# A change to a kernel

A Trainium2 kernel in Tile. Each change is traced through the code before it is run; then its result is given, and at the end why.

## The inputs

The reference program's inputs, by name, type and shape:

~~~text
x: float32 [1250, 512]
src: int32 [21250]
dst: int32 [21250]
edge_attr_64: float32 [21250, 64]
L0_gnn_Wq: float32 [512, 2048]
L0_gnn_bq: float32 [2048]
L0_gnn_Wk: float32 [512, 2048]
L0_gnn_bk: float32 [2048]
L0_gnn_Wv: float32 [512, 2048]
L0_gnn_bv: float32 [2048]
L0_gnn_Wskip: float32 [512, 2048]
L0_gnn_bskip: float32 [2048]
L0_gnn_Wlin: float32 [2048, 512]
L0_gnn_blin: float32 [512]
L0_gnn_gamma: float32 [512]
L0_gnn_beta: float32 [512]
L0_ffn_gate_w: float32 [4, 512]
L0_ffn_thr_w: float32 [1, 512]
L0_ffn_fc1_w: float32 [4, 512, 512]
L0_ffn_lora_A: float32 [4, 512, 16]
L0_ffn_lora_B: float32 [4, 16, 512]
L0_ffn_fc2_w: float32 [4, 512, 512]
L1_gnn_u: float32 [1, 16]
L1_gnn_W1: float32 [576, 1024]
L1_gnn_b1: float32 [1024]
L1_gnn_W2: float32 [1024, 512]
L1_gnn_b2: float32 [512]
L1_ffn_Wq: float32 [512, 512]
L1_ffn_bq: float32 [512]
L1_ffn_Wk: float32 [512, 512]
L1_ffn_bk: float32 [512]
L1_ffn_Wv: float32 [512, 512]
L1_ffn_bv: float32 [512]
L1_ffn_Wo: float32 [512, 512]
L1_ffn_bo: float32 [512]
L1_ffn_g1: float32 [512]
L1_ffn_beta1: float32 [512]
L1_ffn_g2: float32 [512]
L1_ffn_beta2: float32 [512]
L1_ffn_Wg: float32 [512, 8]
L1_ffn_bg: float32 [8]
L1_ffn_W1: float32 [8, 512, 256]
L1_ffn_b1: float32 [8, 256]
L1_ffn_W2: float32 [8, 256, 512]
L1_ffn_b2: float32 [8, 512]
~~~

## The kernel

This version passes the check below. Parts that the changes do not touch are left out, as marked.

~~~python
import math
from contextlib import ExitStack
import concourse.bass as bass
import concourse.tile as tile
from concourse import mybir
from concourse._compat import with_exitstack
from concourse.bass import ds
from concourse.masks import make_identity
F32 = mybir.dt.float32
F16 = mybir.dt.float16
I32 = mybir.dt.int32
AF = mybir.ActivationFunctionType
OP = mybir.AluOpType
AX = mybir.AxisListType
PSUM = bass.MemoryType.PSUM
DRAM = bass.MemoryType.DRAM
P = 128
N = 1250
D = 512
NB = 10
NP = NB * P
LAST = N - (NB - 1) * P
E = 21250
EA = 64
EP, EC = 125, 170
WR = 16
NW = NP // WR
WC = 3
WP = 112
WE = WC * WP
ER = -(-(WE + 31) // 32)
NG = NW // 2
AWIN = [8 * WE // P] * 9 + [-(-7 * WE // P)]
# ... lines 34 to 36 left out
EPS = 1e-5
SA = 4.0
SW = 32.0
SP = 4096.0
NSL = [(0, 417), (417, 417), (834, 416)]
def rows_of(b):
    return LAST if b == NB - 1 else P
class Ctx:
    pass
@with_exitstack
def body(ctx: ExitStack, tc: tile.TileContext, A, out, dbg=None):
    nc = tc.nc
    dbg = dbg or {}
    g = Ctx()
    consts = ctx.enter_context(tc.tile_pool(name="consts", bufs=1))
    dram = ctx.enter_context(tc.tile_pool(name="dram", bufs=1, space=DRAM))
    psum_es = ctx.enter_context(ExitStack())
    psum = psum_es.enter_context(tc.tile_pool(name="psum", bufs=2, space=PSUM))
    small = ctx.enter_context(tc.tile_pool(name="small", bufs=4))
    def bank(tag, name):
        return psum.tile([P, 512], F32, name=name, tag=tag, bufs=2)
    def split(hi, lo, src, scale):
        first = nc.scalar.activation(hi, src, AF.Copy, scale=float(scale))
        nc.vector.scalar_tensor_tensor(lo, src, float(scale), hi, op0=OP.mult, op1=OP.subtract)
        return first
    chains = {}
    def chain(key, ins):
        if key in chains:
            tc.add_manual_dep(ins.ins, chains[key].ins.name, mybir.DependencyInfo(
                mybir.DependencyClass.NoSync, mybir.DependencyReason.DATA), reason=key)
        chains[key] = ins
        return ins
    def split_bias(hi, lo, src, bias):
        nc.scalar.activation(hi, src, AF.Identity, bias=bias)
        nc.vector.scalar_tensor_tensor(lo, src, bias, hi, op0=OP.add, op1=OP.subtract)
    def split_relu(hi, lo, src):
        nc.scalar.activation(hi, src, AF.Relu)
        nc.vector.scalar_tensor_tensor(lo, src, 0.0, hi, op0=OP.max, op1=OP.subtract)
    def mm3(ps, lh, ll, rh, rl, start, stop):
        nc.tensor.matmul(ps, lh, rh, start=start, stop=False)
        nc.tensor.matmul(ps, lh, rl, start=False, stop=False)
        nc.tensor.matmul(ps, ll, rh, start=False, stop=stop)
    minus_half = consts.tile([P, 1], F32)
    nc.vector.memset(minus_half, -0.5)
    def ln_stats(src, eps, tag, n=P):
        st = small.tile([P, 6], F32, name="st", tag=tag + "st")
        nc.vector.bn_stats(st[:n], src)
        mv = small.tile([P, 2], F32, name="mv", tag=tag + "mv")
        nc.vector.bn_aggr(mv[:n], st[:n])
        ve = small.tile([P, 1], F32, name="ve", tag=tag + "ve")
        nc.vector.tensor_scalar(ve[:n], mv[:n, 1:2], float(eps), None, op0=OP.add)
        rs = small.tile([P, 1], F32, name="rs", tag=tag + "rs")
        nc.gpsimd.tensor_tensor(rs[:n], ve[:n], minus_half[:n], op=OP.pow)
        return mv[:n, 0:1], rs[:n]
    def layernorm(dst, src, eps, tag, n=P):
        mu, rs = ln_stats(src, eps, tag, n)
        nc.vector.tensor_scalar(dst, src, mu, rs, op0=OP.subtract, op1=OP.mult)
    def norm_affine(dst, src, gamma, add, eps, tag, n=P):
        mu, rs = ln_stats(src, eps, tag, n)
        nc.vector.scalar_tensor_tensor(dst, src, mu, gamma, op0=OP.subtract, op1=OP.mult)
        nc.vector.scalar_tensor_tensor(dst, dst, rs, add, op0=OP.mult, op1=OP.add)
    def row_bcast(pool, name, src, n):
        t = pool.tile([P, n], F32, name=name)
        nc.sync.dma_start(t, bass.AP(tensor=src.tensor, offset=src.offset, ap=[[0, P], [1, n]]))
        return t
    ident = consts.tile([P, P], F16)
    make_identity(nc, ident)
    onesf = consts.tile([P, 1], F32)
    nc.vector.memset(onesf, 1.0)
    xr = dram.tile([NP, 2 * D], F16, name="xr")
    ud = dram.tile([NP, 4], F32, name="ud")
    Ls = dram.tile([NP, N], F32, name="Ls")
    Gs = dram.tile([NP, 2 * EA + 1], F32, name="Gs")
    skd = dram.tile([NP, D], F32, name="skd")
    xbd = dram.tile([NP, D], F32, name="xbd")
    xad = dram.tile([NP, D], F32, name="xad")
    ghd = dram.tile([NP, P], F16, name="ghd")
# ... lines 114 to 128 stand in the diff
        nc.vector.tensor_copy(thc, thi[:, 1, 0:1])
        df = cp.tile([EP, EC + 1], F16, name="df")
# ... lines 131 to 140 stand in the diff
        hot = cp.tile([EP, NW], F16, name="hot")
# ... lines 142 to 163 stand in the diff
        nc.vector.scalar_tensor_tensor(st[:, :NW], pw[0:1, :NW], float(EC), ge, op0=OP.mult, op1=OP.subtract)
        nc.vector.tensor_scalar(st[:, :NW], st[:, :NW], 0.0, None, op0=OP.max)
        nc.vector.memset(st[:, NW:], float(E))
        over = cp.tile([1, NW], F32, name="over")
        nc.vector.tensor_tensor(over, st[:, 1:], st[:, :NW], op=OP.subtract)
        nc.vector.tensor_scalar(over, over, float(WE), None, op0=OP.is_gt)
# ... lines 170 to 179 stand in the diff
            nc.vector.tensor_scalar(ix[:, j:j + 1], ix[:, 0:1], j, None, op0=OP.add)
        wi = cp.tile([NW, ER, 32, 2], I32, name="wi")
# ... lines 182 to 187 stand in the diff
            nc.vector.tensor_scalar(bit[:, q:q + 1], stc, 16 >> q, 4 - q, op0=OP.bitwise_and, op1=OP.arith_shift_right)
        nc.vector.tensor_copy(on[:, 0], bit)
        nc.vector.tensor_scalar(on[:, 1], bit, -1.0, 1.0, op0=OP.mult, op1=OP.add)
        n = ER * 32
        cur, nxt, keep = (cp.tile([NW, 2, n], F16, name=m) for m in ("wcur", "wnxt", "wkeep"))
        nc.vector.tensor_copy(cur, wi.rearrange("w r e k -> w k (r e)"))
        for q in range(5):
            m, sh = n - (16 >> q), 16 >> q
            nc.vector.tensor_scalar(keep[:, :, :m], cur[:, :, :m], on[:, 1, q:q + 1], None, op0=OP.mult)
# ... lines 197 to 222 stand in the diff
            c = Ctx()
            c.IDX = one.tile([WP, WC, NW], I32, name="IDX")
            c.sta = one.tile([1, NB], I32, name="sta")
            c.badi = one.tile([1, 1], I32, name="badi")
            c.G = G
            c.W = [one.tile([P, 2, 4, D], F16, name=f"W{h}") for h in range(4)]
            c.sk = one.tile([P, 2, 4, D], F16, name="sk")
            c.TB = one.tile([P, 4, 4], F32, name="TB")
            c.brs = one.tile([4, 2, D], F16, name="brs")
            c.u = one.tile([P, 2, 4, 4], F16, name="u")
# ... lines 233 to 273 stand in the diff
                    nc.vector.tensor_copy(x.brl[:, :, 2 * v + k:2 * v + k + 1], bh[:, k, 2 + v, :, None])
            onesq = one.tile([P, P], F32, name="onesq")
            nc.vector.memset(onesq, 1.0)
            bb = one.tile([P, 4, 4], F32, name="bb")
            bs = one.tile([P, 4], F32, name="bs")
            nc.vector.tensor_tensor(bb.rearrange("p a b -> p (a b)"), bc[:, 0], bc[:, 1], op=OP.mult)
            nc.vector.tensor_reduce(bs, bb, axis=AX.X, op=OP.add)
# ... lines 281 to 392 stand in the diff
        nc.vector.reciprocal(cn, cn)
        sel = tmp.tile([P, 4], F16, name="sel")
        nc.vector.memset(sel, 1.0)
        for k in range(2):
            nc.vector.tensor_scalar(sel[:, k:k + 1], gsrc[:, 2 * EA:], 1.0, None, op0=OP.min)
        bb = slice(b * P, (b + 1) * P)
        nc.vector.tensor_tensor(gsrc[:, :EA], gsrc[:, :EA], gsrc[:, EA:2 * EA], op=OP.add)
        gh = tmp.tile([P, P], F16, name="gh")
        nc.scalar.activation(gh[:, :EA], gsrc[:, :EA], AF.Copy, scale=cn)
        nc.vector.scalar_tensor_tensor(gh[:, EA:], gsrc[:, :EA], cn, gh[:, :EA], op0=OP.mult, op1=OP.subtract)
        nc.sync.dma_start(ghd[bb, :], gh)
        return sel
    def turn_sel(tmp, sel):
        pt = psum.tile([4, P], F16, name="pt", tag="t")
        nc.tensor.transpose(pt, sel, ident)
        sT = tmp.tile([4, P], F16, name="sT")
        nc.vector.tensor_copy(sT, pt)
        return sT
    def biases(ps, sT, brs):
        nc.tensor.matmul(ps, sT, brs[:, 0], start=False, stop=False)
        nc.tensor.matmul(ps, sT, brs[:, 1], start=False, stop=True)
    EPA = EPS * (SA * SW) ** 2
    def sparse(es, x):
        G, W, TB, IDX = x.G, x.W, x.TB, x.IDX
        one = es.enter_context(tc.tile_pool(name="s1", bufs=1))
        s = Ctx()
        rid = one.tile([P, NG], F32, name="rid")
        U = one.tile([P, NG], F32, name="U")
        ph = one.tile([P, 2, WC, P], F16, name="sph")
        PTT = [one.tile([P, 2, WC, P], F16, name=f"ptt{i}") for i in range(2)]
        DB = [one.tile([P, WE], F16, name=f"db{i}") for i in range(3)]
        pe = one.tile([P, WE], F32, name="spe")
        XT = [one.tile([P, 2, WC, 8, WP], F16, name=f"xt{i}") for i in range(2)]
        TT = [one.tile([P, 2, 4, 8, WR, 4], F16, name="TT0")]
        xts = s.xts = [one.tile([P, 8, P], F16, name=f"xts{i}") for i in range(3)]
        XG = []
        def more(es):
            xp = es.enter_context(tc.tile_pool(name="sx", bufs=1))
            XG.extend(xp.tile([P, 2, WC, 2 * D], F16, name=f"xg{i}") for i in range(3))
            x.big = XG[:2]
        def tables():
            rid_i = one.tile([P, NG], I32, name="rid_i")
            pi = one.tile([P, 1], I32, name="pi")
            nc.gpsimd.iota(pi, pattern=[[1, 1]], base=0, channel_multiplier=1)
            pd = one.tile([P, 2], I32, name="pd")
            nc.vector.tensor_scalar(pd[:, 0:1], pi, 60, 2, op0=OP.bitwise_and, op1=OP.arith_shift_right)
            nc.vector.tensor_scalar(pd[:, 1:2], pi, 64, 2, op0=OP.bitwise_and, op1=OP.arith_shift_right)
            pdf = one.tile([P, 2], F32, name="pdf")
            nc.vector.tensor_copy(pdf, pd)
            nc.gpsimd.iota(rid_i, pattern=[[32, NG]], base=0, channel_multiplier=0)
            nc.vector.tensor_copy(rid, rid_i)
            nc.vector.tensor_scalar(rid, rid, pdf[:, 0:1], pdf[:, 1:2], op0=OP.add, op1=OP.add)
            uv = ud.rearrange("(g w d) h -> w (d h) g", w=2, d=WR)
            for w in range(2):
                nc.sync.dma_start(U[w * 64:w * 64 + 64], uv[w])
            nc.vector.memset(ph[:, :, :, WP:], 0.0)
        def load_dst(b, slot=None):
            nc.sync.dma_start_transpose(xts[b % 3 if slot is None else slot], xr[b * P:(b + 1) * P, :])
        def fetch_dst(g):
            nc.sync.dma_start(DB[g % 3], dwd[2 * g:2 * g + 2][:, None, :].to_broadcast([2, 64, WE]))
        def gather(g):
            for w in range(2):
                for c in range(WC):
                    q = 2 * g + w
                    nc.gpsimd.indirect_dma_start(out=XG[g % 4][:WP, w, c], out_offset=None, in_=xr[:, :],
                                                 in_offset=bass.IndirectOffsetOnAxis(ap=IDX[:, c, q:q + 1], axis=0))
        def turn(g):
            nc.sync.dma_start_transpose(XT[g % 2].rearrange("p w c k e -> p (w c k) e"), XG[g % 4][:WP].rearrange("p w c n -> p (w c n)"))
        def tnext(q):
            b, k = divmod(q, 4)
            if b >= NB:
                return
            xt, t = xts[b % 3], TT[b % 2]
            ps = bank("t", "pT")
            for m in range(4):
                h, j = divmod(4 * k + m, 4)
                for c in range(4):
                    mm3(ps[:, m * P:(m + 1) * P], G[h][:, 0, c, j * P:(j + 1) * P], G[h][:, 1, c, j * P:(j + 1) * P],
                        xt[:, c], xt[:, 4 + c], c == 0, c == 3)
            for m in range(4):
                h, j = divmod(4 * k + m, 4)
                src = ps[:, m * P:(m + 1) * P].rearrange("p (w d) -> p w d", d=WR)
                split_bias(t[:, 0, j, :, :, h], t[:, 1, j, :, :, h], src, TB[:, h, j:j + 1])
        def soft(g):
            t = TT[g // 4 % 2]
            ps = bank("S", "pS")
            for j in range(4):
                for a, k in ((0, 0), (0, 4), (1, 0)):
                    for w in range(2):
                        q = 2 * (g % 4) + w
                        nc.tensor.matmul(ps[w * 64:w * 64 + 64, :WE], t[:, a, j, q].rearrange("p d h -> p (d h)"),
                                         XT[g % 2][:, w, :, k + j], start=j == 0 and a == 0 and k == 0,
                                         stop=j == 3 and a == 1)
            nc.vector.tensor_scalar(pe, DB[g % 3], rid[:, g:g + 1], -BIG, op0=OP.not_equal, op1=OP.mult)
            mx = small.tile([P, 1], F32, name="mx")
            nc.vector.tensor_tensor_reduce(pe, ps[:, :WE], pe, op0=OP.add, op1=OP.max, scale=1.0, scalar=-BIG, accum_out=mx)
            nm = small.tile([P, 1], F32, name="nm")
            nc.vector.tensor_scalar(nm, mx, -SC, 1e20, op0=OP.mult, op1=OP.min)
            eb = small.tile([P, 1], F32, name="eb")
            uu = U[:, g:g + 1]
            nc.vector.tensor_scalar(eb, nm, uu, uu, op0=OP.subtract, op1=OP.add)
            den = small.tile([P, 1], F32, name="den")
            nc.scalar.activation(pe, pe, AF.Exp, bias=eb, scale=SC, accum_out=den)
            rc = small.tile([P, 1], F32, name="rc")
            nc.vector.tensor_scalar(den, den, 1e-30, 1.0 / SP, op0=OP.max, op1=OP.mult)
            nc.vector.reciprocal(rc, den)
            p2 = ph
            pv = pe.rearrange("p (c e) -> p c e", c=WC)
            nc.scalar.activation(p2[:, 0, :, :WP], pv, AF.Copy, scale=rc)
            nc.vector.scalar_tensor_tensor(p2[:, 1, :, :WP], pv, rc, p2[:, 0, :, :WP], op0=OP.mult, op1=OP.subtract)
        def turn_p(g):
            nc.sync.dma_start_transpose(PTT[g % 2].rearrange("p a c n -> p (a c) n"), ph.rearrange("p a c n -> p (a c n)"))
        def loop():
            with ExitStack() as es:
                one = es.enter_context(tc.tile_pool(name="l1", bufs=1))
                two = es.enter_context(tc.tile_pool(name="l2", bufs=2))
                es.enter_context(tc.manual_schedule())
                XG.append(one.tile([P, 2, WC, 2 * D], F16, name="xg3"))
                TT.append(one.tile([P, 2, 4, 8, WR, 4], F16, name="TT1"))
                ZT = [one.tile([P, 8, 4, P], F16, name=f"ZT{i}") for i in range(2)]
                ZR, PO, FIN, OUT = {}, {}, {}, {}
                gam = row_bcast(one, "gam", A["L0_gnn_gamma"], D)
                def zgroup(g):
                    pt = PTT[g % 2]
                    ps = bank("z", "pz")
                    for c in range(WC):
                        for a, k in ((0, 0), (0, 1), (1, 0)):
                            for w in range(2):
                                ww = slice(w * 64, w * 64 + 64)
                                nc.tensor.matmul(ps[ww], pt[:WP, a, c, ww], XG[g % 4][:WP, w, c, k * D:(k + 1) * D],
# ... lines 523 to 527 left out
                def skip(b, i):
                    if i == 0:
                        PO[b] = bank("fo", "po")
                    xt = xts[b % 3]
                    mm3(PO[b], xt[:, i], xt[:, 4 + i], x.sk[:, 0, i], x.sk[:, 1, i], i == 0, False)
# ... lines 533 to 552 left out
                at = one.tile([P, AC, 2 * EA + 1], F16, name="at")
                nc.vector.memset(at[:, :, 2 * EA:], 1.0)
                WI, WA, RV, GT, OD = {}, {}, {}, {}, {}
                def attr_load(q):
# ... lines 557 to 565 left out
                    src = A["edge_attr_64"][ds(RV[b], P * w), :].rearrange("(p c) e -> p c e", c=w)
# ... lines 567 to 634 left out
        s.more, s.tables, s.load_dst, s.fetch_dst, s.gather = more, tables, load_dst, fetch_dst, gather
        s.turn, s.tnext, s.soft, s.turn_p, s.loop = turn, tnext, soft, turn_p, loop
        return s
    def dense(x):
        with ExitStack() as es:
            fp = es.enter_context(tc.tile_pool(name="gen", bufs=2))
            cp = es.enter_context(tc.tile_pool(name="gen1", bufs=1))
# ... lines 642 to 688 left out
        with ExitStack() as es:
            one = es.enter_context(tc.tile_pool(name="q1", bufs=1))
            two = es.enter_context(tc.tile_pool(name="q2", bufs=2))
# ... lines 692 to 701 left out
            for h in range(4):
                for b in range(NB):
# ... lines 704 to 734 left out
                    pt = one.tile([P, 2, NB, P], F16, name="qPT")
# ... lines 736 to 765 left out
                    else:
                        xi = two.tile([P, D], F32, name="qx")
# ... lines 768 to 794 left out
    def load_w(pool, raws, name, src, nk, width, scale=SW, t=None, tag="rw"):
        if t is None:
            t = pool.tile([P, 2, nk, width], F16, name=name)
        step = max(1, 1024 // width)
# ... lines 799 to 827 left out
    def norm_T(b, pool):
        y = pool.tile([P, D], F32, name="yn")
        layernorm(y, xs[:, b], EPS, "n")
        yr = pool.tile([P, 2, D], F16, name="yr")
# ... lines 832 to 834 left out
    def stage_b(es, raws, f1):
        one = es.enter_context(tc.tile_pool(name="b1", bufs=1))
        two = es.enter_context(tc.tile_pool(name="b2", bufs=2))
        sm = es.enter_context(tc.tile_pool(name="bsm", bufs=4))
# ... lines 839 to 847 left out
        cf = one.tile([P, 2, D], F16, name="cf")
# ... lines 849 to 853 left out
        def gate(b):
# ... lines 855 to 874 left out
            ws = sm.tile([P, 2], F32, name="gws2")
# ... lines 876 to 881 left out
        for s in range(5):
            n0 = s * 256
            w2 = [gate(2 * s), gate(2 * s + 1)]
# ... lines 885 to 906 left out
            for o in range(2):
# ... lines 908 to 915 left out
                lh = sm.tile([P, P], F16, name="lh")
                split(lh[:, :64], lh[:, 64:], l2f, SA)
                pt = psum.tile([P, P], F16, name="ptl", tag="S")
# ... lines 919 to 925 left out
    def stage_c(es, raws, b2):
        one = es.enter_context(tc.tile_pool(name="c1", bufs=1, side="right"))
        two = es.enter_context(tc.tile_pool(name="c2", bufs=2, side="right"))
# ... lines 929 to 933 left out
        w1 = load_w(one, raws, "w1", A["L1_gnn_W1"], 4, 1024)
# ... lines 935 to 943 left out
        w2 = load_w(one, raws, "w2", A["L1_gnn_W2"], 8, D)
# ... lines 945 to 976 left out
    def values(vp, raws, wqk, vhl):
        v1 = vp
        wv = load_w(v1, raws, "Wv", A["L1_ffn_Wv"], 4, D)
# ... lines 980 to 986 left out
        for b in range(NB):
# ... lines 988 to 994 left out
            pr = ps.rearrange("p (h d) -> p h d", h=8)
            split(vhl[:, b, :, 0], vhl[:, b, :, 1], pr, 1.0 / SW)
    def attention(dl, wqk, bqk, vhl):
        with ExitStack() as es:
            qk = es.enter_context(tc.tile_pool(name="atqk", bufs=2, side="right"))
            big = es.enter_context(tc.tile_pool(name="atbig", bufs=5, side="right"))
            at = es.enter_context(tc.tile_pool(name="at1", bufs=1, side="right"))
            two = es.enter_context(tc.tile_pool(name="at2", bufs=2, side="right"))
            sm = es.enter_context(tc.tile_pool(name="dsm", bufs=4, side="right"))
# ... lines 1004 to 1008 left out
            QS, KD, PTD, CX, PE = {}, {}, {}, {}, {}
            scale = 0.125 / (SA * SW) ** 2
            hlp = dl.enter_context(tc.tile_pool(name="dhl", bufs=1))
            def proj(hp):
                QS[hp] = qk.tile([P, 2, NP], F16, name="qs")
                KD[hp] = qk.tile([P, 2, 2, NP], F16, name="kd")
                for v in range(2):
# ... lines 1016 to 1024 left out
                    for e in range(2):
                        src = slice(e * 64, e * 64 + 64)
# ... lines 1027 to 1061 left out
            def av(hp, e, s):
                pt = PTD[hp, e, s]
# ... lines 1064 to 1109 left out
    def attn_out(es, ctxT, ps3):
        two = es.enter_context(tc.tile_pool(name="ao2", bufs=2))
        one = es.enter_context(tc.tile_pool(name="ao1", bufs=1))
        sm = es.enter_context(tc.tile_pool(name="aosm", bufs=4))
# ... lines 1114 to 1116 left out
        g1 = row_bcast(one, "g1", A["L1_ffn_g1"], D)
# ... lines 1118 to 1120 left out
        def fin(b):
# ... lines 1122 to 1131 left out
            yr = two.tile([P, 2, D], F16, name="yr")
# ... lines 1133 to 1151 left out
    def moe():
        with ExitStack() as es:
            wp = es.enter_context(tc.tile_pool(name="mow", bufs=1, side="right", reuse_waits="tile"))
# ... lines 1155 to 1203 left out
            slot = mo.tile([P, NB], I32, name="slot")
# ... lines 1205 to 1297 left out
    raws = rs_.enter_context(tc.tile_pool(name="raws", bufs=3, side="right"))
# ... lines 1299 to 1314 left out
    wqk = [wp.tile([P, 2, 4, D], F16, name=n) for n in ("wq", "wk")]
    with tc.tile_pool(name="dv", bufs=1) as vp:
# ... lines 1317 to 1373 left out
~~~

## The check

Each version is built for the chip and then run in the instruction-level simulator with its race detector on. The run must end, and the outputs must be finite and agree with the reference within bounds. A version can fail by a data race, a semaphore race, a deadlock, NaN or inf, wrong values, a read of memory that it has not written, or a refusal by the build. The simulator fills memory that was never written with NaN and refuses most reads of bytes that still belong to an earlier tile. Tile gives a tile its slot at its first write; tiles of one tag take their slots in the order in which the code first writes them, while other ready work may be reordered; a deadlock over slots is found when the kernel is built. The race detector takes semaphore waits and drains, with what follows from them, as order. Queue order serves between TensorE's matmuls and transposes, except in the row-tile case below; on another engine it does not order a compute instruction's write after an earlier compute instruction's read, whatever the distance. It also counts as data races, when nothing orders them, two engines on one PSUM bank and 32-partition quadrant, reads included; two matmuls from different row tiles of one tiling mode into one bank and quadrant; and two Pool instructions in which different Q7 cores both read or both write the same 16 partitions, the cores being counted from each operand's start partition. A wait on an engine's compute instruction covers its earlier compute instructions. Most reads of SBUF or PSUM bytes last written under another tensor's name are refused, padding included.

## Change 1, to the kernel above

~~~diff
--- before.py
+++ after.py
@@ -114,15 +114,16 @@
     cfd = dram.tile([P, 2, D], F16, name="cfd")
     dwd = dram.tile([NW, WE], F16, name="dwd")
     SC = 1.0 / (math.sqrt(D) * SA * SA * SW)
-    def edge_windows(cp, stc, sta, badi):
+    def edge_windows(cp, x):
         di = cp.tile([EP, EC + 1], I32, name="di")
         d = A["ends"][1]
-        nc.sync.dma_start(di[:EP - 1], bass.AP(tensor=d.tensor, offset=d.offset, ap=[[EC, EP - 1], [1, EC + 1]]))
-        nc.sync.dma_start(di[EP - 1:, :EC], bass.AP(tensor=d.tensor, offset=d.offset + EC * (EP - 1), ap=[[EC, 1], [1, EC]]))
-        nc.sync.dma_start(di[EP - 1:, EC:], bass.AP(tensor=d.tensor, offset=d.offset + E - 1, ap=[[1, 1], [1, 1]]))
+        nc.scalar.dma_start(di[:EP - 1], bass.AP(tensor=d.tensor, offset=d.offset, ap=[[EC, EP - 1], [1, EC + 1]]))
+        nc.scalar.dma_start(di[EP - 1:, :EC], bass.AP(tensor=d.tensor, offset=d.offset + EC * (EP - 1), ap=[[EC, 1], [1, EC]]))
+        nc.scalar.dma_start(di[EP - 1:, EC:], bass.AP(tensor=d.tensor, offset=d.offset + E - 1, ap=[[1, 1], [1, 1]]))
         thi = cp.tile([P, 2, NW], I32, name="thi")
         nc.gpsimd.iota(thi[:, 0], pattern=[[WR, NW]], base=0, channel_multiplier=0)
         nc.gpsimd.iota(thi[:, 1], pattern=[[0, NW]], base=0, channel_multiplier=WR)
+        yield
         thr = cp.tile([P, NW], F16, name="thr")
         nc.vector.tensor_copy(thr, thi[:, 0])
         thc = cp.tile([P, 1], F32, name="thc")
@@ -131,10 +132,10 @@
         nc.vector.tensor_copy(df, di)
         ends2 = cp.tile([EP, 2], F32, name="ends2")
         nc.vector.tensor_copy(ends2, di[:, 0:EC + 1:EC])
-        junk = cp.tile([EP, EC], F32, name="junk")
-        nc.vector.tensor_tensor(junk, df[:, :EC], df[:, 1:], op=OP.is_gt)
+        junk = cp.tile([P, EC], F32, name="junk")
+        nc.vector.tensor_tensor(junk[:EP], df[:, :EC], df[:, 1:], op=OP.is_gt)
         viol = cp.tile([EP, 1], F32, name="viol")
-        nc.vector.tensor_reduce(viol, junk, axis=AX.X, op=OP.add)
+        nc.vector.tensor_reduce(viol, junk[:EP], axis=AX.X, op=OP.add)
         cmp = cp.tile([EP, 2, NW], F16, name="cmp")
         for k in range(2):
             nc.vector.tensor_scalar(cmp[:, k], thr[:EP], ends2[:, k:k + 1], None, op0=OP.is_gt)
@@ -142,22 +143,26 @@
         nc.vector.tensor_tensor(hot, cmp[:, 0], cmp[:, 1], op=OP.subtract)
         one16 = cp.tile([EP, 1], F16, name="one16")
         nc.vector.memset(one16, 1.0)
-        pc = bank("S", "pc")
+        yield
+        pc = bank("t", "pc")
         nc.tensor.matmul(pc[:NW, :EC], hot, df[:, :EC], start=True, stop=True)
         nc.tensor.matmul(pc[:NW, EC:EC + 1], cmp[:, 0], one16, start=True, stop=True)
         nc.tensor.matmul(pc[0:1, EC + 1:EC + 2], onesf[:EP], viol, start=True, stop=True)
+        yield
         cg = cp.tile([NW, 2], F16, name="cg")
         gef = cp.tile([NW, 1], F32, name="gef")
-        jw = cp.tile([NW, EC], F32, name="jw")
-        nc.vector.tensor_scalar(jw, pc[:NW, :EC], thc[:NW], None, op0=OP.is_ge, op1=OP.add, accum_out=gef)
+        nc.vector.tensor_scalar(junk[:NW], pc[:NW, :EC], thc[:NW], None, op0=OP.is_ge, op1=OP.add, accum_out=gef)
         nc.vector.tensor_copy(cg[:, 0:1], pc[:NW, EC:EC + 1])
         nc.vector.tensor_copy(cg[:, 1:2], gef)
         sf = cp.tile([NW, 1], F32, name="sf")
         nc.vector.scalar_tensor_tensor(sf, pc[:NW, EC:EC + 1], float(EC), gef, op0=OP.mult, op1=OP.subtract)
-        nc.vector.tensor_scalar(stc, sf, 0.0, None, op0=OP.max)
-        pw = bank("S", "pw")
+        x.stc = cp.tile([NW, 1], I32, name="stc")
+        nc.vector.tensor_scalar(x.stc, sf, 0.0, None, op0=OP.max)
+        yield
+        pw = bank("t", "pw")
         for k in range(2):
             nc.tensor.matmul(pw[0:1, k * NW:(k + 1) * NW], cg[:, k:k + 1], ident[:NW, :NW], start=True, stop=True)
+        yield
         st = cp.tile([1, NW + 1], F32, name="st")
         ge = cp.tile([1, NW], F32, name="ge")
         nc.vector.tensor_copy(ge, pw[0:1, NW:2 * NW])
@@ -170,10 +175,12 @@
         bad = cp.tile([1, 2], F32, name="bad")
         nc.vector.tensor_reduce(bad[:, 0:1], over, axis=AX.X, op=OP.add)
         nc.vector.tensor_tensor(bad[:, 1:2], bad[:, 0:1], pc[0:1, EC + 1:EC + 2], op=OP.add)
-        nc.vector.tensor_copy(badi, bad[:, 1:2])
-        nc.vector.tensor_scalar(sta[:, :NB - 1], st[:, 0:NW - 8:8], float(E - AWIN[0] * P), None, op0=OP.min)
-        nc.vector.tensor_scalar(sta[:, NB - 1:], st[:, NW - 8:NW - 7], float(E - AWIN[-1] * P), None, op0=OP.min)
-    def window_ends(cp, stc, IDX):
+        nc.vector.tensor_copy(x.badi, bad[:, 1:2])
+        nc.vector.tensor_scalar(x.sta[:, :NB - 1], st[:, 0:NW - 8:8], float(E - AWIN[0] * P), None, op0=OP.min)
+        nc.vector.tensor_scalar(x.sta[:, NB - 1:], st[:, NW - 8:NW - 7], float(E - AWIN[-1] * P), None, op0=OP.min)
+        yield
+    def window_ends(cp, x):
+        stc = x.stc
         ix = cp.tile([NW, ER], I32, name="ix")
         nc.vector.tensor_scalar(ix[:, 0:1], stc, 5, None, op0=OP.arith_shift_right)
         for j in range(1, ER):
@@ -182,6 +189,7 @@
         for j in range(ER):
             nc.gpsimd.indirect_dma_start(out=wi[:, j].rearrange("w e k -> w (e k)"), out_offset=None, in_=A["pairs"],
                                          in_offset=bass.IndirectOffsetOnAxis(ap=ix[:, j:j + 1], axis=0))
+        yield
         bit = cp.tile([NW, 5], I32, name="bit")
         on = cp.tile([NW, 2, 5], F32, name="on")
         for q in range(5):
@@ -197,26 +205,15 @@
             nc.vector.scalar_tensor_tensor(nxt[:, :, :m], cur[:, :, sh:n], on[:, 0, q:q + 1], keep[:, :, :m], op0=OP.mult, op1=OP.add)
             n = m
             cur, nxt = nxt, cur
-        ww = cp.tile([NW, 2, WC, WP], F16, name="ww")
+        ww = nxt.rearrange("w k n -> w (k n)")[:, :2 * WE].rearrange("w (k c p) -> w k c p", k=2, c=WC)
         nc.vector.tensor_copy(ww, cur[:, :, :WE].rearrange("w k (p c) -> w k c p", c=WC))
-        nc.sync.dma_start(dwd, ww[:, 1].rearrange("w c p -> w (c p)"))
+        nc.scalar.dma_start(dwd, ww[:, 1].rearrange("w c p -> w (c p)"))
+        yield
         for c in range(WC):
             pt = psum.tile([WP, NW], F16, name="pti", tag="S")
             nc.tensor.transpose(pt, ww[:, 0, c], ident[:NW, :NW])
-            nc.vector.tensor_copy(IDX[:, c], pt)
-    def load_split(spl, raws, src, r0, name, add_eye=False, step=2, eng=None):
-        t = spl.tile([P, 2, 4, D], F16, name=name, tag="spl")
-        for k in range(0, 4, step):
-            load_piece(raws, t, src, r0, k, step, add_eye, eng)
-        return t
-    def load_piece(raws, t, src, r0, k, step, add_eye=False, eng=None):
-        r = raws.tile([P, 2, D], F32, name="raw", tag="raw")
-        chain("ld", (eng or nc.gpsimd).dma_start(r[:, :step], src[r0 + k * P:r0 + (k + step) * P, :].rearrange("(k p) n -> p k n", p=P)))
-        if add_eye:
-            for q in range(step):
-                c = k + q
-                nc.vector.tensor_tensor(r[:, q, c * P:(c + 1) * P], r[:, q, c * P:(c + 1) * P], ident, op=OP.add)
-        chain("sp", split(t[:, 0, k:k + step], t[:, 1, k:k + step], r[:, :step], SW))
+            nc.vector.tensor_copy(x.IDX[:, c], pt)
+        yield
     def stage_a(G):
         with ExitStack() as es:
             one = es.enter_context(tc.tile_pool(name="a1", bufs=1))
@@ -233,41 +230,76 @@
             c.cst = one.tile([P, 4], F32, name="cst")
             c.brl = one.tile([P, 16, 4], F16, name="brl")
             s = sparse(es, c)
-            fold_scores(c, s)
-            s.more(es)
-            fold_values(c, s)
+            fold(c, s, es)
             flag = nc.values_load(c.badi[0:1, 0:1], min_val=0, max_val=E + NW)
             with tc.If(flag > 0) as cmp:
                 dense(c)
             with cmp.Else():
                 s.loop()
-    def prod(l, r, done):
-        for i in range(4):
-            ps = bank("fo", "pf")
-            for c in range(4):
-                mm3(ps, l[:, 0, c, i * P:(i + 1) * P], l[:, 1, c, i * P:(i + 1) * P], r[:, 0, c], r[:, 1, c],
-                    c == 0, c == 3)
-            done(i, ps)
-    def fold_scores(x, s):
-        with ExitStack() as es:
-            one = es.enter_context(tc.tile_pool(name="f1", bufs=1))
-            two = es.enter_context(tc.tile_pool(name="f2", bufs=2))
-            raws = es.enter_context(tc.tile_pool(name="fraw", bufs=5))
-            spl = es.enter_context(tc.tile_pool(name="fspl", bufs=3))
-            G = x.G
-            stc = one.tile([NW, 1], I32, name="stc")
-            wq, wk = (spl.tile([P, 2, 4, D], F16, name=n, tag="spl") for n in ("wq", "wk"))
-            for k in range(4):
-                for t, n in ((wq, "wqT"), (wk, "wkT")):
-                    load_piece(raws, t, A[n], 0, k, 1, eng=nc.sync)
-            pgs = [bank(t, "pg0") for t in ("fo", "fo", "z", "z")]
-            for c in range(4):
-                for i in range(4):
-                    mm3(pgs[i], wq[:, 0, c, i * P:(i + 1) * P], wq[:, 1, c, i * P:(i + 1) * P], wk[:, 0, c], wk[:, 1, c],
-                        c == 0, c == 3)
-            bc = one.tile([P, 4, 16], F32, name="bc")
-            bh = one.tile([P, 2, 4, 16], F16, name="bh")
-            nc.scalar.dma_start(bc, A["bcols"])
+    def fold(x, s, es):
+        G = x.G
+        wes = es.enter_context(ExitStack())
+        raws = wes.enter_context(tc.tile_pool(name="fraw", bufs=4, side="right"))
+        spl = wes.enter_context(tc.tile_pool(name="fspl", bufs=4, side="right"))
+        tmp = wes.enter_context(tc.tile_pool(name="ftmp", bufs=1, side="right"))
+        fes = wes.enter_context(ExitStack())
+        one = fes.enter_context(tc.tile_pool(name="f1", bufs=1))
+        two = fes.enter_context(tc.tile_pool(name="f2", bufs=2))
+        man = wes.enter_context(ExitStack())
+        man.enter_context(tc.manual_schedule())
+        todo, pieces, loaded = [], [], []
+        clock = Ctx()
+        clock.pe, clock.dve = 6.0, 5.0
+        def aux(cost, fn, *a):
+            todo.append((cost, fn, a))
+        def step():
+            cost, fn, a = todo.pop(0)
+            fn(*a)
+            clock.dve += cost
+        def until(cond):
+            while not cond():
+                step()
+        def unit(pe, dve, fn, *a):
+            fn(*a)
+            clock.pe += pe
+            clock.dve += dve
+            while todo and clock.dve + todo[0][0] <= clock.pe:
+                step()
+        def ahead(n=1):
+            for _ in range(min(n, len(pieces))):
+                w, src, r0, k, n_, eye = pieces.pop(0)
+                r = raws.tile([P, 2, D], F32, name="raw", tag="raw")
+                nc.sync.dma_start(r[:, :n_], src[r0 + k * P:r0 + (k + n_) * P, :].rearrange("(k p) n -> p k n", p=P))
+                loaded.append((w, r, k, n_, eye))
+        def piece():
+            if not loaded:
+                ahead()
+            w, r, k, n, eye = loaded.pop(0)
+            if w.t is None:
+                w.t = spl.tile([P, 2, 4, D], F16, name="wspl", tag="spl")
+            if eye:
+                for q in range(n):
+                    c = k + q
+                    nc.vector.tensor_tensor(r[:, q, c * P:(c + 1) * P], r[:, q, c * P:(c + 1) * P], ident, op=OP.add)
+            split(w.t[:, 0, k:k + n], w.t[:, 1, k:k + n], r[:, :n], SW)
+            w.done = k + n
+            ahead()
+        def weight(src, r0, eye=False, step=2):
+            w = Ctx()
+            w.t, w.done = None, 0
+            for k in range(0, 4, step):
+                pieces.append((w, src, r0, k, step, eye))
+                aux(0.58 * step, piece)
+            return w
+        def ready(w, n=4):
+            until(lambda: w.done >= n)
+        bc = one.tile([P, 4, 16], F32, name="bc")
+        bh = one.tile([P, 2, 4, 16], F16, name="bh")
+        bet = one.tile([P, D], F32, name="bet")
+        lb = one.tile([P, 4, 4, 16], F32, name="lb")
+        lbs = one.tile([P, 2, 4, 4, 64], F16, name="lbs")
+        nc.gpsimd.memset(lbs, 0.0)
+        def columns():
             split(bh[:, 0], bh[:, 1], bc, SA)
             for v in range(2):
                 for k in range(2):
@@ -281,112 +313,183 @@
             pcst = bank("S", "pcst")
             nc.tensor.matmul(pcst[:, :4], onesq, bs, start=True, stop=True)
             nc.vector.tensor_scalar(x.cst, pcst[:, :4], 1.0 / math.sqrt(D), None, op0=OP.mult)
-            def vec(w, b, h, dst_fn):
-                pb = bank("S", "pb")
+        def lora():
+            for e in range(4):
+                o = slice(e * 16, e * 16 + 16)
+                split(lbs[:, 0, e, :, o], lbs[:, 1, e, :, o], lb[:, e], SW)
+        XI, ST = {}, {}
+        def norm_load(b):
+            if b < NB:
+                n = rows_of(b)
+                XI[b] = two.tile([P, D], F32, name="xi", bufs=3)
+                if n < P:
+                    nc.vector.memset(XI[b], 0.0)
+                nc.scalar.dma_start(XI[b][:n], A["x"][b * P:b * P + n, :])
+        def norm_stats(b):
+            if b < NB:
+                ST[b] = ln_stats(XI[b], EPS, "a")
+        def norm_rows(b):
+            y = one.tile([P, D], F32, name="y")
+            mu, rs = ST.pop(b)
+            nc.vector.tensor_scalar(y, XI[b], mu, rs, op0=OP.subtract, op1=OP.mult)
+            nc.gpsimd.tensor_tensor(XI[b], XI[b], bet, op=OP.add)
+            nc.sync.dma_start(xbd[b * P:(b + 1) * P, :], XI.pop(b))
+            yr = two.tile([P, 2, D], F16, name="yr")
+            split(yr[:, 0], yr[:, 1], y, SA)
+            nc.sync.dma_start(xr[b * P:(b + 1) * P, :], yr)
+            norm_stats(b + 1)
+            norm_load(b + 3)
+        def part(dst, w1, w2, i):
+            ps = bank("fo", "pf")
+            l, r = w1.t, w2.t
+            for c in range(4):
+                mm3(ps, l[:, 0, c, i * P:(i + 1) * P], l[:, 1, c, i * P:(i + 1) * P], r[:, 0, c], r[:, 1, c], c == 0, c == 3)
+            split(dst[:, 0, i], dst[:, 1, i], ps, 1.0 / SW)
+        def first(pgs, w1, w2, c):
+            l, r = w1.t, w2.t
+            for i in range(4):
+                mm3(pgs[i], l[:, 0, c, i * P:(i + 1) * P], l[:, 1, c, i * P:(i + 1) * P], r[:, 0, c], r[:, 1, c], c == 0, c == 3)
+        def vecs(w1, w2, h):
+            pb = bank("S", "pb")
+            for v, w in enumerate((w2.t, w1.t)):
                 for j in range(4):
                     for c in range(4):
                         q = h * 4 + c
-                        mm3(pb[:, j:j + 1], w[:, 0, c, j * P:(j + 1) * P], w[:, 1, c, j * P:(j + 1) * P],
-                            bh[:, 0, b, q:q + 1], bh[:, 1, b, q:q + 1], c == 0, c == 3)
-                dst_fn(pb[:, :4])
-            def norm_rows(b):
-                n = rows_of(b)
-                xi = two.tile([P, D], F32, name="xi")
-                if n < P:
-                    nc.vector.memset(xi, 0.0)
-                nc.sync.dma_start(xi[:n], A["x"][b * P:b * P + n, :])
-                y = two.tile([P, D], F32, name="y")
-                layernorm(y, xi, EPS, "a")
-                yr = two.tile([P, 2, D], F16, name="yr")
-                split(yr[:, 0], yr[:, 1], y, SA)
-                nc.sync.dma_start(xr[b * P:(b + 1) * P, :], yr)
-                nc.gpsimd.tensor_tensor(xi, xi, bet, op=OP.add)
-                nc.sync.dma_start(xbd[b * P:(b + 1) * P, :], xi)
-            bet = row_bcast(one, "bet", A["L0_gnn_beta"], D)
-            for h in range(4):
-                if h > 0:
-                    wq = load_split(spl, raws, A["wqT"], h * D, "wq")
-                    wk = load_split(spl, raws, A["wkT"], h * D, "wk")
-                    prod(wq, wk, lambda i, ps: split(G[h][:, 0, i], G[h][:, 1, i], ps, 1.0 / SW))
-                else:
-                    for i in range(4):
-                        split(G[0][:, 0, i], G[0][:, 1, i], pgs[i], 1.0 / SW)
-                vec(wk, 0, h, lambda p: nc.vector.tensor_copy(x.TB[:, h], p))
-                vec(wq, 1, h, lambda p: split(x.u[:, 0, :, h], x.u[:, 1, :, h], p, 1.0 / SA))
-                if h == 0:
-                    edge_windows(one, stc, x.sta, x.badi)
-                    window_ends(one, stc, x.IDX)
-                for b in range(3 * h, min(3 * h + 3, NB)):
-                    norm_rows(b)
-            for b in range(NB):
-                s.load_dst(b, 1 + b % 2)
-                xt = s.xts[1 + b % 2]
-                pr = bank("S", "pr")
-                for i in range(4):
-                    mm3(pr[:, :4], xt[:, i], xt[:, 4 + i], x.u[:, 0, i], x.u[:, 1, i], i == 0, i == 3)
-                ut = two.tile([P, 4], F32, name="ut")
-                nc.vector.scalar_tensor_tensor(ut, pr[:, :4], 1.0 / (SA * SW * math.sqrt(D)), x.cst, op0=OP.mult, op1=OP.add)
-                nc.sync.dma_start(ud[b * P:(b + 1) * P, :], ut)
-            lb = one.tile([P, 4, 4, 16], F32, name="lb")
-            nc.gpsimd.dma_start(lb, A["loraBT"].rearrange("e (k p) r -> p e k r", p=P))
-            lbs = one.tile([P, 2, 4, 4, P], F16, name="lbs")
-            nc.gpsimd.memset(lbs, 0.0)
-            for e in range(4):
-                for q in range(2):
-                    o = q * 64 + e * 16
-                    split(lbs[:, 0, e, :, o:o + 16], lbs[:, 1, e, :, o:o + 16], lb[:, e], SW)
-            pc = bank("z", "pcf")
-            for e in range(4):
-                f2 = load_split(spl, raws, A["fc2T"][e], 0, "f2")
-                for k in range(4):
-                    mm3(pc, lbs[:, 0, e, k], lbs[:, 1, e, k], f2[:, 0, k], f2[:, 1, k], e == 0 and k == 0, e == 3 and k == 3)
-            cf = one.tile([P, 2, D], F16, name="cf")
-            split(cf[:, 0], cf[:, 1], pc, 1.0 / SW)
-            nc.sync.dma_start(cfd, cf)
-    def fold_values(x, s):
-        with ExitStack() as es:
-            one = es.enter_context(tc.tile_pool(name="g1", bufs=1))
-            two = es.enter_context(tc.tile_pool(name="g2", bufs=2))
-            raws = es.enter_context(tc.tile_pool(name="graw", bufs=3))
-            spl = es.enter_context(tc.tile_pool(name="gspl", bufs=4))
-            s.load_dst(0)
-            s.load_dst(1)
-            s.tables()
-            for q in range(4):
-                s.tnext(q)
-            bls = one.tile([4, D], F32, name="bls")
-            nc.vector.memset(bls, 0.0)
-            nc.sync.dma_start(bls[2:3], A["L0_gnn_blin"][None])
-            brow = one.tile([4, D], F32, name="brow")
-            nc.vector.tensor_scalar(brow, bls, SA * SW, None, op0=OP.mult)
-            psk = [bank(t, "psk") for t in ("t", "t", "z", "z")]
-            for h in range(4):
-                wl = load_split(spl, raws, A["L0_gnn_Wlin"], h * D, "wl", add_eye=h == 0)
-                ws = load_split(spl, raws, A["wsT"], h * D, "ws")
-                for i in range(4):
-                    for c in range(4):
-                        mm3(psk[i], ws[:, 0, c, i * P:(i + 1) * P], ws[:, 1, c, i * P:(i + 1) * P], wl[:, 0, c], wl[:, 1, c],
-                            h == 0 and c == 0, h == 3 and c == 3)
-                wv = load_split(spl, raws, A["wvT"], h * D, "wv")
-                prod(wv, wl, lambda i, ps: split(x.W[h][:, 0, i], x.W[h][:, 1, i], ps, 1.0 / SW))
-                pb = bank("S", "pbr")
-                for c in range(4):
-                    lh = x.brl[:, h * 4 + c]
-                    nc.tensor.matmul(pb[:4], lh, wl[:, 0, c], start=c == 0, stop=False)
-                    nc.tensor.matmul(pb[:4], lh, wl[:, 1, c], start=False, stop=c == 3)
-                nc.vector.tensor_tensor(brow, brow, pb[:4], op=OP.add)
-                if h == 0:
-                    for g in range(3):
-                        s.gather(g)
-                        s.fetch_dst(g)
-                    s.turn(0)
-                    s.turn(1)
-                if h == 2:
-                    s.soft(0)
-                    s.turn_p(0)
+                        mm3(pb[:, 4 * v + j:4 * v + j + 1], w[:, 0, c, j * P:(j + 1) * P], w[:, 1, c, j * P:(j + 1) * P],
+                            bh[:, 0, v, q:q + 1], bh[:, 1, v, q:q + 1], c == 0, c == 3)
+            nc.vector.tensor_copy(x.TB[:, h], pb[:, :4])
+            split(x.u[:, 0, :, h], x.u[:, 1, :, h], pb[:, 4:8], 1.0 / SA)
+        UT = {}
+        def alone(b):
+            xt = s.xts[1 + b % 2]
+            pr = bank("S", "pr")
             for i in range(4):
-                split(x.sk[:, 0, i], x.sk[:, 1, i], psk[i], 1.0 / SW)
-            split(x.brs[:, 0], x.brs[:, 1], brow, 1.0)
+                mm3(pr[:, :4], xt[:, i], xt[:, 4 + i], x.u[:, 0, i], x.u[:, 1, i], i == 0, i == 3)
+            ut = tmp.tile([P, 4], F32, name="ut", bufs=2)
+            nc.vector.scalar_tensor_tensor(ut, pr[:, :4], 1.0 / (SA * SW * math.sqrt(D)), x.cst, op0=OP.mult, op1=OP.add)
+            nc.scalar.dma_start(ud[b * P:(b + 1) * P, :], ut)
+        def skip(psk, wl, ws, h, i):
+            l, r = ws.t, wl.t
+            for c in range(4):
+                mm3(psk[i], l[:, 0, c, i * P:(i + 1) * P], l[:, 1, c, i * P:(i + 1) * P], r[:, 0, c], r[:, 1, c],
+                    h == 0 and c == 0, h == 3 and c == 3)
+        def rows(wl, h, brow):
+            pb = bank("S", "pbr")
+            for c in range(4):
+                lh = x.brl[:, h * 4 + c]
+                nc.tensor.matmul(pb[:4], lh, wl.t[:, 0, c], start=c == 0, stop=False)
+                nc.tensor.matmul(pb[:4], lh, wl.t[:, 1, c], start=False, stop=c == 3)
+            nc.vector.tensor_tensor(brow, brow, pb[:4], op=OP.add)
+        def lora2(pc, e, f2):
+            for k in range(4):
+                mm3(pc[:64], lbs[:, 0, e, k], lbs[:, 1, e, k], f2.t[:, 0, k], f2.t[:, 1, k], e == 0 and k == 0, e == 3 and k == 3)
+        ew = edge_windows(one, x)
+        wins = window_ends(one, x)
+        qk = [None] * 4
+        qk[0] = Ctx(), Ctx()
+        for w in qk[0]:
+            w.t, w.done = None, 0
+        for k in range(4):
+            for w, n in zip(qk[0], ("wqT", "wkT")):
+                pieces.append((w, A[n], 0, k, 1, False))
+                aux(0.58, piece)
+        ahead(4)
+        next(ew)
+        nc.scalar.dma_start(bc, A["bcols"])
+        for b in range(3):
+            norm_load(b)
+        nc.scalar.dma_start(bet, bass.AP(tensor=A["L0_gnn_beta"].tensor, offset=A["L0_gnn_beta"].offset, ap=[[0, P], [1, D]]))
+        nc.scalar.dma_start(lb, A["loraBT"].rearrange("e (k p) r -> p e k r", p=P))
+        aux(1.5, next, ew)
+        aux(0.9, columns)
+        aux(1.0, norm_stats, 0)
+        qk[1] = weight(A["wqT"], D), weight(A["wkT"], D)
+        aux(1.0, next, ew)
+        for b in range(3):
+            aux(1.9, norm_rows, b)
+        aux(1.0, next, wins)
+        qk[2] = weight(A["wqT"], 2 * D), weight(A["wkT"], 2 * D)
+        aux(1.0, next, ew)
+        for b in range(3, 6):
+            aux(1.9, norm_rows, b)
+        aux(6.0, next, wins)
+        qk[3] = weight(A["wqT"], 3 * D), weight(A["wkT"], 3 * D)
+        for b in range(6, NB):
+            aux(1.9, norm_rows, b)
+        aux(1.2, lora)
+        f2 = [weight(A["fc2T"][e], 0) for e in range(4)]
+        vals = []
+        for h in range(4):
+            vals.append((weight(A["L0_gnn_Wlin"], h * D, eye=h == 0), weight(A["wsT"], h * D), weight(A["wvT"], h * D)))
+        pgs = [bank(t, "pg0") for t in ("fo", "fo", "z", "z")]
+        for c in range(4):
+            for w in qk[0]:
+                ready(w, c + 1)
+            unit(2.56, 0, first, pgs, *qk[0], c)
+        for i in range(4):
+            unit(0, 0.6, split, G[0][:, 0, i], G[0][:, 1, i], pgs[i], 1.0 / SW)
+        unit(2.5, 0.2, vecs, *qk[0], 0)
+        next(ew)
+        for h in range(1, 4):
+            for w in qk[h]:
+                ready(w)
+            for i in range(4):
+                unit(2.56, 0.6, part, G[h], *qk[h], i)
+            unit(2.5, 0.2, vecs, *qk[h], h)
+            if h == 1:
+                next(ew)
+            if h == 2:
+                next(wins)
+        pc = bank("z", "pcf")
+        for e in range(4):
+            ready(f2[e])
+            if e == 0:
+                s.load_dst(0, 1)
+                s.load_dst(1, 2)
+            unit(2.56, 0, lora2, pc, e, f2[e])
+        for b in range(NB):
+            unit(0.3, 0.1, alone, b)
+            if b + 2 < NB:
+                s.load_dst(b + 2, 1 + b % 2)
+        cf = one.tile([64, 2, D], F16, name="cf")
+        split(cf[:, 0], cf[:, 1], pc[:64], 1.0 / SW)
+        for q in range(2):
+            nc.scalar.dma_start(cfd[q * 64:q * 64 + 64], cf)
+        fes.close()
+        s.more(es)
+        s.load_dst(0)
+        s.load_dst(1)
+        s.tables()
+        for g in range(3):
+            s.gather(g)
+            s.fetch_dst(g)
+        brow = tmp.tile([4, D], F32, name="brow")
+        nc.vector.memset(brow, 0.0)
+        nc.sync.dma_start(brow[2:3], A["L0_gnn_blin"][None])
+        nc.vector.tensor_scalar(brow, brow, SA * SW, None, op0=OP.mult)
+        for q in range(4):
+            unit(2.56, 1.1, s.tnext, q)
+        psk = [bank(t, "psk") for t in ("t", "t", "z", "z")]
+        for h in range(4):
+            wl, ws, wv = vals[h]
+            ready(wl)
+            ready(ws)
+            if h == 1:
+                s.turn(0)
+                s.turn(1)
+            for i in range(4):
+                unit(2.56, 0, skip, psk, wl, ws, h, i)
+            unit(1.7, 0.6, rows, wl, h, brow)
+            ready(wv)
+            for i in range(4):
+                unit(2.56, 0.6, part, x.W[h], wv, wl, i)
+            if h == 2:
+                s.soft(0)
+                s.turn_p(0)
+        for i in range(4):
+            split(x.sk[:, 0, i], x.sk[:, 1, i], psk[i], 1.0 / SW)
+        split(x.brs[:, 0], x.brs[:, 1], brow, 1.0)
+        wes.close()
     def counts(tmp, b, gsrc):
         cn = tmp.tile([P, 1], F32, name="cn")
         nc.vector.tensor_scalar(cn, gsrc[:, 2 * EA:], 1.0, None, op0=OP.max)
~~~

### Trace

1. The diff, hunk by hunk.
   - `edge_windows` becomes a generator with six yields. Its loads move to `nc.scalar`. `junk` grows to [128,170] and also replaces `jw`. `pc` and `pw` move from bank tag "S" to "t". `stc` becomes `x.stc`.
   - `window_ends` becomes a generator with three yields. `ww` becomes a view of `nxt`, and the `dwd` store moves to `nc.scalar`.
   - `load_split`, `load_piece` and their `chain` edges go.
   - `stage_a` calls one `fold`. It has right-side pools `fraw` (4), `fspl` (tag "spl", 4 slots) and `ftmp`, pools `f1` and `f2`, `manual_schedule`, and a list `todo` drained by a model clock.
   - `lbs` shrinks to 64 columns and `pcf` to 64 rows; `cfd` is written by two DMAs.
   - Value folding uses the same "spl" slots.

2. Do the generators get enough calls, in a usable order? `ew` has six yields and six calls: one in setup, three aux, one after `vecs` 0, one at h==1. `wins` has three yields and three calls. A generator cannot run its segments out of order, so the one danger is `stc = x.stc` before segment 4 of `ew` has set it. That needs the clock.

3. Clock, start: pe 6.0, dve 5.0. `ready` for c=0 runs two pieces (dve 6.16). After `first` c=0, pe is 8.56 and four more pieces run (8.48). After c=1, pe 11.12, the last two run (9.64). After c=2, pe 13.68, `ew` segment 2, `columns` and `norm_stats` run (13.04). After c=3, pe 16.24, both wq1 pieces run (15.36). The four splits and `vecs` 0 give pe 18.74, dve 17.96, with nothing else drained. The direct `next(ew)` is segment 3. `bh` was written by `columns` before `vecs` 0 reads it.

4. h=1: `ready` runs both wk1 pieces (20.28). After part 1, segment 4 runs and sets `x.stc`. After `vecs`, pe 31.48, `wins` segment 1 runs. So `x.stc` exists at that read. Direct `next(ew)` is segment 5, aux gives segment 6 during h=2. At h==2 the direct `next(wins)` runs segment 2 and the aux of 6.0 runs segment 3 before wq3; all three run before `gather`.

5. Views and shapes. ER is ceil(367/32) = 12, so `nxt` holds 2·384 = 768 elements per row and `ww` takes 672 of them. It is the same tensor name, and the copy reads `cur`, the other buffer. `junk[:NW]` is written by VectorE after its own earlier use; Tile tracks that. `lbs` has four 16-column groups filling 64, memset first; `pc[:64]` is read as 64 rows, and both halves of `cfd` are stored. Nothing wrong here.

6. Banks. `pc` and `pw` hold both "t" slots until segment 6; nothing else asks for "t" before `tnext`. `pcf` on "z" follows the drained `pgs`. `psk` takes t,t,z,z after `tnext` and `pcf` are drained. No conflict.

7. Do the "spl" slots suffice in the first phase? wq0, wk0, wq1, wk1 fill four. wq2 is first written in `ready` at h=2, after `vecs` 0 has been issued, so it reuses a finished slot. wq3 follows `vecs` 1. The f2 tiles follow `vecs` 2 and 3. Each wait is on earlier PE work.

8. Is this still so for the values? Totals before them: pe 80.44, dve 81.24, with 24 pieces of 1.16 left, in the order wl, ws, wv per h. `unit` drains whenever `clock.dve + todo[0][0] <= clock.pe`; no test there counts free slots. Per h the PE cost is 10.24 + 1.7 + 10.24 = 22.18 and the dve cost is 3.0 + 6.96 = 9.96, so pieces run ahead.

9. h=0: `ready` gives wl0 and ws0 (85.88).
   - Skip i=2, pe 88.12: wv0 first piece. Skip i=3, pe 90.68: wv0 second, wl1 both (90.52). Slots: wl0, ws0, wv0, wl1.
   - `rows`, pe 92.38: ws1 first piece (92.28). With slots taken from a free pool it gets ws0's, finished by the skips.
   - Part 0, pe 94.94: ws1 second (94.04). Part 1, pe 97.50: wv1 both (96.96). Part 2, pe 100.06: wl2 both (99.88).

10. Does wv1 already hang? It needs wl0's or wv0's slot, both last read by part 3. On PE, part 2 waits only for part 0's split and part 3 only for part 1's split (tag "fo" has two banks), and both splits precede wv1 on ScalarE. Part 3 can run, so wv1 waits but gets its slot. wl2 gets the other.

11. Part 3, pe 102.62: ws2 first piece (101.64). Live: wl1, ws1, wv1, wl2. It waits for ws1, last read by the h=1 skips. Those need only `psk` banks and splits already queued, so this wait also ends.

12. h=1, after skip i=0: pe 105.18, dve 101.64. Drained: ws2 second (102.80), wv2 first (103.96), wv2 second (105.12). Live now: wl1, wv1, wl2, ws2. wl2 and ws2 serve h=2, so wv2 must wait for wl1 or wv1. Both are last read by `part(x.W[1], wv, wl, 3)`.

13. Follow it. wv2's first write is `nc.scalar.activation(hi, ...)` in `piece`, issued before all four parts of h=1. Their own `split` of `ps` also begins on ScalarE and stands behind it. The Trainium skill's PSUM page gives ScalarE's queue as strict FIFO. Part 2 needs a "fo" bank freed by part 0's split; that split is behind wv2; wv2 waits for part 3; part 3 comes after part 2 on PE. The cycle closes: wv2 split, part 3, part 2, part 0 split, wv2 split.

14. Can something break it? `raws` has its data, so loads are not at fault. A slot rotation instead of a free pool would only block sooner (ws1 on wl0). Moving part 0's split ahead of wv2 would break it, but the code is inside `manual_schedule()`, and the clock bookkeeping only makes sense if the written order holds. How freely that mode reorders is not printed.

15. Other places. `alone(b)` precedes `load_dst(b + 2, 1 + b % 2)` on the same slot, tracked. `XI` has three buffers, and `norm_load(b + 3)` follows the store of b. `brow` is memset, loaded and scaled in order. None of these fails.

16. Weighing: no race or unwritten read was found. The slot cycle at wv2 follows from the printed numbers if written order is kept per engine, and it would be met at build. The forecast is a deadlock; the doubt is the scheduler's freedom in step 14.

Verdict before the run: it deadlocks (chance of passing: 29 in 100).

### Result

The version deadlocked.

~~~text
DeadlockException: Deadlock detected!
Tile wspl_2018 (needed by I-2019, InstActivation from kernel.py::59) is waiting for a slot of tag 'spl' of pool 'fspl' (bufs=4); all of that tag's slots are held by wspl_1889, wspl_1947, wspl_1971, wspl_1995.
Tile pf_2122 (needed by I-2123, InstMatmult from kernel.py::76) is waiting for a slot of tag 'fo' of pool 'psum' (bufs=2); all of that tag's slots are held by pf_2092, pf_2107.
Tile raw_2021 (needed by I-2022, InstDMACopy from kernel.py::272) is waiting for a slot of tag 'raw' (without tag= or offset=, a tile's tag is its name) of pool 'fraw' (bufs=4); all of that tag's slots are held by raw_1974, raw_1978, raw_1998, raw_2016.
If the tiles on a line above must be live at the same time, raise bufs= for their tag or give some of them another tag.
  line 1473, in kernel: with _tile.TileContext(nc) as tc:
~~~

## Trying a fix

Steps 12 and 13 found it. `wspl_2018` is wv2; holders 1889, 1947, 1971, 1995 are wl1, wv1, wl2, ws2. `pf_2122` is part 2, behind `pf_2092` and `pf_2107`. The drain loop in `unit` must count slots and stop before a fifth unfinished weight.

~~~diff
--- before.py
+++ after.py
@@ -251,4 +251,7 @@
         clock = Ctx()
         clock.pe, clock.dve = 6.0, 5.0
+        clock.live = 0
+        def room():
+            return todo[0][1] is not piece or (loaded or pieces)[0][0].t is not None or clock.live < 4
         def aux(cost, fn, *a):
             todo.append((cost, fn, a))
@@ -264,5 +267,5 @@
             clock.pe += pe
             clock.dve += dve
-            while todo and clock.dve + todo[0][0] <= clock.pe:
+            while todo and clock.dve + todo[0][0] <= clock.pe and room():
                 step()
         def ahead(n=1):
@@ -278,4 +281,5 @@
             if w.t is None:
                 w.t = spl.tile([P, 2, 4, D], F16, name="wspl", tag="spl")
+                clock.live += 1
             if eye:
                 for q in range(n):
@@ -430,4 +434,5 @@
             unit(0, 0.6, split, G[0][:, 0, i], G[0][:, 1, i], pgs[i], 1.0 / SW)
         unit(2.5, 0.2, vecs, *qk[0], 0)
+        clock.live -= 2
         next(ew)
         for h in range(1, 4):
@@ -437,4 +442,5 @@
                 unit(2.56, 0.6, part, G[h], *qk[h], i)
             unit(2.5, 0.2, vecs, *qk[h], h)
+            clock.live -= 2
             if h == 1:
                 next(ew)
@@ -448,4 +454,5 @@
                 s.load_dst(1, 2)
             unit(2.56, 0, lora2, pc, e, f2[e])
+            clock.live -= 1
         for b in range(NB):
             unit(0.3, 0.1, alone, b)
@@ -480,8 +487,10 @@
             for i in range(4):
                 unit(2.56, 0, skip, psk, wl, ws, h, i)
+            clock.live -= 1
             unit(1.7, 0.6, rows, wl, h, brow)
             ready(wv)
             for i in range(4):
                 unit(2.56, 0.6, part, x.W[h], wv, wl, i)
+            clock.live -= 2
             if h == 2:
                 s.soft(0)
~~~

A drained piece now opens a weight tile only when fewer than four have readers still to be written, so its slot wait points only at earlier code. `ready` can still force a step, but by then the previous weights are retired, so at most four stay live. No tile is added and the space total is unchanged. The risk is a race or a wrong value later in `fold` or in the left-out lines, which the build never let run. Chance of passing: 72 in 100.

The patched version passed the check.

The run confirms that the guarded drain ends the deadlock and that the check reports no second fault behind it on the paths it ran; it was not on a chip. The patch cures the fault and gives up some preparation ahead. "must count slots" is too strong: for this cycle it is enough that wv2's first write stand behind part 1's split of h=1. The decrements for scores and lora were not tested alone.

## Why change 1 failed

The deciding rule is that a tile's first write must not wait for its slot on work that itself waits for something behind that write on the same in-order engine. Work written later is allowed if its own waits end without the write, as step 10 shows for wv1. It rests on the slot count in the message and on the written order that `manual_schedule()` keeps on each engine. Before change 1 the values also had four slots (`gspl`) and the scores three (`fspl`), but each `load_split` stood close before its use, and no cost clock ran it ahead.

On a chip. The build stops while the instructions are being ordered, so no program exists and nothing reaches a chip.

The trace in hindsight. The forecast of a deadlock was right. Steps 12 and 13 decided it, and the message shows both the four live weights and the wait for a "fo" bank.

One sentence of step 14 is false: moving only part 0's split ahead of wv2 would let part 2 run, but part 3 would still need a "fo" bank from the split of part 1 or part 2, and both stand behind wv2, so the cycle would remain.

Step 9 assumed a free pool of slots, and the holders fit that. Step 14 left open how far `manual_schedule` reorders; the result settles that part 0's split was not moved ahead here. The trace named no second fault, and the patched version passed.

To carry over. When weights are prepared ahead by a cost clock under a manual schedule, list the live tiles of the tag at each early first write. Check that the slot it needs is freed by work that can finish without anything behind that write on the same in-order engine. A matmul that must first get a PSUM bank drained behind the write cannot.
